# A change to a kernel

A Trainium2 kernel in raw Bass. Each change is traced through the code before it is run; then its result is given, and at the end why.

## The inputs

From the reference program:

~~~python
kernel_name = 'mk_adj_resnorm_d1_adj_r2_20b569'
_drawn_inputs = setup_inputs
def setup_inputs(seed: int=0):
    np.random.seed(seed)
    _w = jnp.asarray
    def _rec_inputs():
        import jax
        import jax.numpy as jnp
        _gk = jax.random.key(seed)
        x = 0.0002141 + 1 * jax.random.normal(jax.random.fold_in(_gk, 1), (8192, 128), jnp.float32)
        _a = jax.random.bernoulli(jax.random.fold_in(_gk, 2), 0.000976562, (8192, 8192))
        _a = jnp.logical_or(_a, jnp.swapaxes(_a, -1, -2))
        _a = jnp.logical_or(_a, jnp.eye(8192, dtype=bool))
        adj = _a.astype(jnp.int32)
        return (x, adj)
    x, adj = _rec_inputs()
    def _L0_gnn_setup():
        import jax, jax.numpy as jnp
        import numpy as np
        N, IN_DIM, OUT_DIM, K = (3072, 128, 32, 4)
        NEG_SLOPE = 0.2
        key = jax.random.key(seed)
        k1, k2, k3, k4 = jax.random.split(key, 4)
        h = jax.random.normal(k1, (N, IN_DIM), dtype=jnp.float32)
        adj = jax.random.randint(k2, (N, N), 0, 2, dtype=jnp.int32)
        W = jax.random.normal(k3, (OUT_DIM * K, IN_DIM), dtype=jnp.float32) * (1.414 / np.sqrt(IN_DIM))
        a = jax.random.normal(k4, (K, 2 * OUT_DIM), dtype=jnp.float32) * (1.414 / np.sqrt(OUT_DIM))
        return {'h': h, 'adj': adj, 'W': W, 'a': a}
    _L0_gnn_all = _L0_gnn_setup()
    _L0_gnn_in = {k: v for k, v in _L0_gnn_all.items() if k in ('W', 'a')}
    del _L0_gnn_all
    return {'x': x, 'adj': adj, 'L0_gnn_W': _L0_gnn_in['W'], 'L0_gnn_a': _L0_gnn_in['a']}
def setup_inputs(seed=0):
    import zlib
    import numpy as np
    out = dict(_drawn_inputs(seed))
    spreads = {}
    factors = {}
    for name, (base, spread) in spreads.items():
        noise = np.random.default_rng([zlib.crc32(name.encode()), seed]).standard_normal(out[name].shape)
        drawn = base * np.exp(spread * noise) if base else spread * noise
        out[name] = jnp.asarray(drawn.astype(out[name].dtype))
    for name, factor in factors.items():
        out[name] = (out[name] * factor).astype(out[name].dtype)
    return out
~~~

## The kernel

This version passes the check below. Lines that stand in the diff are not repeated here, as marked.

~~~python
from contextlib import ExitStack
import concourse.bass as bass
# ... lines 3 to 8 stand in the diff
    P = 128
    N, D_IN = x.shape
    HEADS, D_OUT = a.shape[0], a.shape[1] // 2
    D_ALL = HEADS * D_OUT
    SLOPE, EPS = 0.2, 1e-5
# ... lines 14 to 30 stand in the diff
    CH = BC + FC
    CHUNKS = IB * HEADS
# ... lines 33 to 42 stand in the diff
            return ctx.enter_context(nc.sbuf_tensor(name, shape, dt))
        def sem(name):
            return ctx.enter_context(nc.semaphore(name))
# ... lines 46 to 67 stand in the diff
        alpha = sb("alpha", [P, JB, HEADS], fp32)
        beta = sb("beta", [P, JB, HEADS], fp32)
        d_part = sb("d_part", [P, HEADS], fp32)
        d_max = sb("d_max", [P, HEADS], fp32)
        wh_part = sb("wh_part", [P, 2 * XT], fp32)
        wh_big = sb("wh_big", [P, 2], fp32)
# ... lines 74 to 82 stand in the diff
        rden = sb("rden", [P, IB, HEADS], fp32)
        stats = sb("stats", [P, IB, 6], fp32)
        mv = sb("mv", [P, IB, 2], fp32)
        rstd = sb("rstd", [P, IB], fp32)
        eps_t = sb("eps_t", [P, 1], fp32)
        half_t = sb("half_t", [P, IB], fp32)
# ... lines 89 to 100 stand in the diff
        xT_psum = sem("xT_psum")
        xT_copied = sem("xT_copied")
        wT_psum = sem("wT_psum")
        proj_set = sem("proj_set")
        wh_psum = sem("wh_psum")
        wh_copied = sem("wh_copied")
        s_copied = sem("s_copied")
        s_stored = sem("s_stored")
        s_loaded = [sem(f"s_loaded{n}") for n in range(2)]
        d_part_set = sem("d_part_set")
        d_max_set = sem("d_max_set")
        args_set = sem("args_set")
        exps_set = sem("exps_set")
# ... lines 114 to 134 stand in the diff
        res_loaded = sem("res_loaded")
        var_set = sem("var_set")
        rstd_set = sem("rstd_set")
        y_set = sem("y_set")
        stored = sem("stored")
# ... lines 140 to 149 stand in the diff
        def _(sync):
            sync.sem_inc(stored, 16 * LEAD)
            sync.sem_inc(s_stored, 16 * LEAD)
            sync.dma_start(w_sb, W[:, :]).then_inc(w_loaded, 16)
            sync.wait_ge(consts_set, 1)
            for h in range(HEADS):
                for side in range(2):
                    sync.dma_start(a_blk[h * D_OUT:(h + 1) * D_OUT, side * HEADS + h:side * HEADS + h + 1],
                                   a[h:h + 1, side * D_OUT:(side + 1) * D_OUT].rearrange("o n -> n o")
                                   ).then_inc(w_loaded, 16)
# ... lines 160 to 166 stand in the diff
            x_tile(0, 0, False)
            x_tile(1, 1, False)
            with sync.Fori(0, XT // 2 - 1) as u:
                t = 2 * u
                for n in range(2):
                    x_tile(t + n + 2, n, True)
                    s_store(t + n, n)
            for n in range(2):
                s_store(XT - 2 + n, n)
            sync.wait_ge(s_stored, 16 * done(XT))
# ... lines 177 to 192 stand in the diff
                group(g, 1)
# ... lines 194 to 206 stand in the diff
            nc.gpsimd.memset(half_t[:, :], -0.5)
            nc.gpsimd.memset(identb[:, :], 0.0)
            nc.gpsimd.memset(identf, 0.0).then_inc(consts_set, 1)
            pool.wait_ge(consts_set, 1)
            nc.gpsimd.affine_select(out=identb[:, :], in_=identb[:, :], compare_op=ALU.not_equal, fill=1.0,
                                    base=0, pattern=[[-1, P]], channel_multiplier=1).then_inc(consts_set, 1)
            nc.gpsimd.affine_select(out=identf, in_=identf, compare_op=ALU.not_equal, fill=1.0,
                                    base=0, pattern=[[-1, P]], channel_multiplier=1).then_inc(consts_set, 1)
            pool.wait_ge(d_part_set, 1)
            nc.gpsimd.partition_all_reduce(d_max[:, :], d_part[:, :], P, bass.bass_isa.ReduceOp.max).then_inc(d_max_set, 1)
            pool.wait_ge(d_part_set, 2)
            nc.gpsimd.partition_all_reduce(wh_big[:, 1:2], wh_big[:, 0:1], P, bass.bass_isa.ReduceOp.max).then_inc(d_max_set, 1)
            with pool.Fori(0, JB // TJ // NW) as u:
                m = NW * u
                for n in range(NW):
# ... lines 222 to 262 stand in the diff
            with act.Fori(0, XT // 2) as u:
                t = 2 * u
                for n in range(2):
                    act.wait_ge(xT_psum, t + n + 1)
                    if n == 0:
                        act.wait_ge(wh_psum, done(t))
                    nc.scalar.copy(xT[:, n], tr[n][:, :]).then_inc(xT_copied, 1)
                for n in range(2):
                    act.wait_ge(wh_psum, done(t + n + 1))
                    act.wait_ge(s_stored, 16 * done(t))
                    nc.scalar.copy(s_row[:, n], sp[n][0:HEADS, :]).then_inc(s_copied, 1)
            act.wait_ge(args_set, 1)
            nc.scalar.activation(Bv[:, :, :], Bv[:, :, :], ACT.Exp)
            nc.scalar.activation(Fv[:, :, :], Fv[:, :, :], ACT.Exp, scale=SLOPE)
            nc.scalar.activation(alpha[:, :, :], alpha[:, :, :], ACT.Exp)
            nc.scalar.activation(beta[:, :, :], beta[:, :, :], ACT.Exp).then_inc(exps_set, 1)
            with act.Fori(0, JB // TJ // NW) as u:
                m = NW * u
                for part, ready in ((0, wide_set), (1, rest1_set), (2, rest2_set)):
                    for n in range(NW):
                        act.wait_ge(ready, m + n + 1)
                        blk = bass.ds((m + n) * TJ, TJ)
                        last = nc.scalar.copy(G[:, blk, :, part, :], wide[n][:, :, :, 0])
                        if part == 0:
# ... lines 287 to 308 stand in the diff
                for b in range(BANKS // 2, BANKS):
                    n_ch = chunks_of(b)
# ... lines 311 to 319 stand in the diff
                group(g, 1)
                group(g + 1, 0)
            group(GROUPS - 1, 1)
            take_sums(GROUPS - 1)
        @block.vector
        def _(dve):
            links = [0]
            def link(ins):
# ... lines 328 to 334 stand in the diff
                for n in range(2):
                    dve.wait_ge(wh_psum, done(t + n + 1))
                    for half in range(2):
                        src = acc[2 * n + half][:, 0:2 * PC].rearrange("p (b c) -> p b c", b=2)
                        blk = bass.ds((t + n) * IB + 2 * half, 2)
                        nc.vector.tensor_copy(Wh[:, blk, :], src[:, :, 0:D_ALL])
                        nc.vector.tensor_reduce(wh_part[:, bass.ds(2 * (t + n) + half, 1)], src[:, :, 0:D_ALL], AX.XY,
                                                ALU.max, apply_absolute_value=True)
                        nc.vector.tensor_copy(sd[:, blk, :], src[:, :, D_ALL:PC]).then_inc(wh_copied, 1)
            dve.wait_ge(wh_copied, done(2 * XT))
            s_c, d_c = sd[:, :, 0:HEADS], sd[:, :, HEADS:2 * HEADS]
            nc.vector.tensor_reduce(d_part[:, :], d_c.rearrange("p j h -> p h j"), AX.X, ALU.max).then_inc(d_part_set, 1)
            dve.wait_ge(dve_chain, link(nc.vector.tensor_reduce(wh_big[:, 0:1], wh_part[:, :], AX.X, ALU.max)))
            nc.vector.tensor_scalar(wh_big[:, 0:1], wh_big[:, 0:1], 1.0, None, ALU.max).then_inc(d_part_set, 1)
            dve.wait_ge(d_max_set, 1)
            D_b = d_max[:, :].unsqueeze(1).to_broadcast([P, JB, HEADS])
            nc.vector.tensor_tensor(Bv[:, :, :], d_c, D_b, ALU.subtract)
            nc.vector.tensor_tensor(Fv[:, :, :], d_c, D_b, ALU.subtract)
            dve.wait_ge(dve_chain, link(nc.vector.tensor_tensor(alpha[:, :, :], s_c, D_b, ALU.add)))
            dve.wait_ge(dve_chain, link(nc.vector.scalar_tensor_tensor(
                beta[:, :, :], alpha[:, :, :], SLOPE, alpha[:, :, :], ALU.mult, ALU.max)))
            zs = late[:, 0:JB * HEADS].rearrange("p (j h) -> p j h", h=HEADS)
            dve.wait_ge(dve_chain, link(nc.vector.tensor_tensor(zs, alpha[:, :, :], beta[:, :, :], ALU.subtract)))
            dve.wait_ge(dve_chain, link(nc.vector.scalar_tensor_tensor(
                beta[:, :, :], alpha[:, :, :], SLOPE, beta[:, :, :], ALU.mult, ALU.subtract)))
            dve.wait_ge(dve_chain, link(nc.vector.tensor_scalar(d_steep, d_neg, STEEP, None, ALU.mult)))
            nc.vector.tensor_scalar(d_neg, d_neg, -1.0, None, ALU.mult)
            nc.vector.tensor_copy(alpha[:, :, :], zs).then_inc(args_set, 1)
            dve.wait_ge(d_max_set, 2)
            dve.wait_ge(dve_chain, link(nc.vector.tensor_scalar(
                sigma[:, 0:1].bitcast(i32), wh_big[:, 1:2].bitcast(i32), EXPONENT_BITS, None, ALU.bitwise_and)))
# ... lines 366 to 372 stand in the diff
                for k, v in enumerate((Bv, Fv)):
                    vb = v[:, blk, :]
                    nc.vector.tensor_copy(wide[n][:, :, :, k, D_OUT], vb)
                    last = nc.vector.tensor_tensor(wide[n][:, :, :, k, 0:D_OUT], wh,
                                                   vb.unsqueeze(3).to_broadcast([P, TJ, HEADS, D_OUT]), ALU.mult)
                last.then_inc(wide_set, 1)
            dve.wait_ge(args_set, 1)
            with dve.Fori(0, JB // TJ // NW) as u:
                m = NW * u
                for n in range(NW):
                    dve.wait_ge(part_set, done(3 * m - NW + n + 1))
                    weigh(m, n)
                for n in range(NW):
                    dve.wait_ge(part_set, done(3 * m + n + 1))
                    blk = bass.ds((m + n) * TJ, TJ)
                    for t in range(TJ):
                        last = nc.vector.scalar_tensor_tensor(
                            F[:, (m + n) * TJ + t, :, 1, :], wide[n][:, t, :, 1], sigma[:, 0:1],
                            F[:, (m + n) * TJ + t, :, 0, :], ALU.mult, ALU.subtract)
# ... lines 392 to 428 stand in the diff
                    return v.rearrange("p b h -> p (b h)").unsqueeze(2).to_broadcast([P, CHUNKS, width])
                top, low = acc_sb[:, :, 0:HC], acc_sb[:, :, BC:BC + HC]
# ... lines 431 to 497 stand in the diff
                group(g, 1)
                group(g + 1, 0)
            group(GROUPS - 1, 1, last=True)
            take_sums(GROUPS - 1)
            for _ in finish(GROUPS - 1):
# ... lines 503 to 510 stand in the diff
            nc.tensor.matmul(sp[0][:, P:PC], w_sb, a_blk[:, :], start=True, stop=True).then_inc(wT_psum, 1)
            pe.wait_ge(proj_set, 1)
            with pe.Fori(0, XT // 2) as u:
                t = 2 * u
                for n in range(2):
                    pe.wait_ge(x_loaded[n], 8 * t + 16)
                    pe.wait_ge(xT_copied, done(t))
                    for b in range(IB):
                        last = nc.tensor.transpose(tr[n][:, b * P:(b + 1) * P], xr[:, n, b], identf)
                    last.then_inc(xT_psum, 1)
                for n in range(2):
                    pe.wait_ge(xT_copied, done(t + n + 1))
                    if n == 0:
                        pe.wait_ge(wh_copied, done(2 * t))
                        pe.wait_ge(s_copied, done(t))
                    for b in range(IB):
                        nc.tensor.matmul(acc[2 * n + b // 2][:, (b % 2) * PC:(b % 2 + 1) * PC],
# ... lines 528 to 585 stand in the diff
                for b in range(BANKS):
                    nc.tensor.matmul(acc[b][:, USED:USED + 2], identb[:, :], zeros[:, :], start=True, stop=False,
                                     skip_group_check=True)
            def close_sums():
                for b in range(BANKS):
# ... lines 591 to 614 stand in the diff
    import concourse.bacc as bacc
    from concourse.bass_utils import run_bass_kernel_spmd
    nc = bacc.Bacc("TRN2", target_bir_lowering=False, num_devices=1)
    arrays, args = {}, []
    for name in _INS:
        v = np.ascontiguousarray(inputs[name])
        arrays[f"in_{name}"] = v
        args.append(nc.dram_tensor(f"in_{name}", v.shape, mybir.dt.from_np(v.dtype), kind="ExternalInput").ap())
    shape = inputs["x"].shape
    args.append(nc.dram_tensor("out", shape, mybir.dt.float32, kind="ExternalOutput").ap())
    gat_layernorm(nc, *args)
    r = run_bass_kernel_spmd(nc, [arrays], core_ids=[0])
    return r.results[0]["out"]
~~~

## The check

Each version is built for the chip and then run in the instruction-level simulator with its race detector on. The run must end, and the outputs must be finite and agree with the reference within bounds. A version can fail by a data race, a semaphore race, a deadlock, NaN or inf, wrong values, a read of memory that it has not written, or a refusal by the build. The simulator fills memory that was never written with NaN and refuses most reads of bytes that still belong to an earlier tile.

## Change 1, to the kernel above

~~~diff
--- before.py
+++ after.py
@@ -3,6 +3,7 @@
 from concourse import mybir
 def gat_layernorm(nc, x, adj, W, a, out):
     fp32, bf16, fp16, i32 = mybir.dt.float32, mybir.dt.bfloat16, mybir.dt.float16, mybir.dt.int32
+    u8, i8, fp8 = mybir.dt.uint8, mybir.dt.int8, mybir.dt.float8e4
     ALU = mybir.AluOpType
     ACT = mybir.ActivationFunctionType
     AX = mybir.AxisListType
@@ -14,17 +15,21 @@
     STEEP = 2.0 ** 40
     EXPONENT_BITS = 0x7F800000
     TINY = 1e-37
-    IB = 4
+    ONES = 0x01010101
+    U, E = 2, 2
+    IB = U * E
     ROWS = IB * P
     GROUPS = N // ROWS
+    QUADS = N // ROWS
     JB = N // P
     TJ = 4
     NW = 4
-    OCT = 8
-    OCTS = JB // OCT
     XT = N // ROWS
-    NB = 4
-    NM = 2 * NB
+    NA = 4
+    N8 = 2
+    NS = 4
+    NL = 2
+    WORDS = ROWS * IB // 4
     HC = D_OUT + 1
     BP, FP = 3, 2
     BC, FC = BP * HC, FP * HC
@@ -33,10 +38,10 @@
     PER_BANK = 512 // CH
     BANKS = -(-CHUNKS // PER_BANK)
     USED = PER_BANK * CH
-    ACT_HEADS = 3
-    POOL_HEAD = 0
-    DVE_HEAD = 3
     PC = D_ALL + 2 * HEADS
+    DVE_TILES = [(n, 3) for n in range(IB)] + [(3, 2), (3, 1)]
+    POOL_TILES = []
+    ACT_TILES = [(n, h) for n in range(IB) for h in range(HEADS) if (n, h) not in DVE_TILES + POOL_TILES]
     ctx = ExitStack()
     with ctx:
         def sb(name, shape, dt):
@@ -46,22 +51,23 @@
         G_words = sb("G", [P, JB, HEADS * BC], bf16)
         G = G_words[:, :, :].rearrange("p j (h s c) -> p j h s c", h=HEADS, s=BP)
         F = sb("F", [P, JB, HEADS, FP, HC], fp16)
-        M = sb("M", [P, JB, HEADS, FP, HC], fp16)
         s_all = sb("s_all", [P, 2, HEADS, ROWS], fp32)
-        adj_t = sb("adj_t", [P, 2, IB, OCT * P], bf16)
-        mask = sb("mask", [P, NM, ROWS], bf16)
-        step = sb("step", [P, NB, ACT_HEADS, ROWS], bf16)
-        T = sb("T", [P, NB, HEADS, ROWS], bf16)
+        adj_t = sb("adj_t", [P, NA, IB, ROWS], i32)
+        edge = sb("edge", [P, N8, IB, ROWS], i8)
+        step = sb("step", [P, NS, HEADS, WORDS], i32)
+        rest = sb("rest", [P, NL, HEADS, WORDS], i32)
         xr = sb("xr", [P, 2, IB, D_IN], fp32)
         res, y = xr[:, 0], xr[:, 1]
-        T_words = T[:, :, :, :].rearrange("p n h r -> p (n h r)").bitcast(fp32)
-        w_sb, identf, proj = T_words[:, 0:D_IN], T_words[:, D_IN:D_IN + P], T_words[:, D_IN + P:D_IN + P + PC]
+        edge16 = edge[:, :, :, :].bitcast(bf16)
+        step_u8, step_f8, rest_f8 = (
+            t[:, :, :, :].bitcast(dt).rearrange("p n h (u i e) -> p n h u i e", u=U, e=E)
+            for t, dt in ((step, u8), (step, fp8), (rest, fp8)))
+        S_words = step[:, :, :, :].rearrange("p n h w -> p (n h w)").bitcast(fp32)
+        w_sb, identf, proj = S_words[:, 0:D_IN], S_words[:, D_IN:D_IN + P], S_words[:, D_IN + P:D_IN + P + PC]
         a_blk = sb("a_blk", [P, 2 * HEADS], fp32)
         identb = sb("identb", [P, P], bf16)
         zeros = sb("zeros", [P, 2], bf16)
-        d_act = sb("d_act", [P, OCT, ACT_HEADS], fp32)
-        d_dve = sb("d_dve", [P, OCT], fp32)
-        s_row = T_words[0:HEADS, D_IN + P + PC:D_IN + P + PC + 2 * ROWS].rearrange("p (n r) -> p n r", n=2)
+        s_row = S_words[0:HEADS, D_IN + P + PC:D_IN + P + PC + 2 * ROWS].rearrange("p (n r) -> p n r", n=2)
         sd = sb("sd", [P, JB, 2 * HEADS], fp32)
         d_steep, d_neg = sd[:, :, 0:HEADS], sd[:, :, HEADS:2 * HEADS]
         Bv, Fv = (s_all[:, 1, h, 0:JB * HEADS].rearrange("p (j h) -> p j h", h=HEADS) for h in range(2))
@@ -74,9 +80,9 @@
         sigma = sb("sigma", [P, 2], fp32)
         late = sb("late", [P, CHUNKS * CH], fp32)
         WIDE = TJ * HEADS * 2 * HC
-        in_T = D_IN + P + PC + 2 * ROWS
+        in_S = D_IN + P + PC + 2 * ROWS
         wide = [part.rearrange("p (t h k c) -> p t h k c", t=TJ, h=HEADS, k=2)
-                for start, words in ((0, late), (in_T, T_words))
+                for start, words in ((0, late), (in_S, S_words))
                 for part in (words[:, start + n * WIDE:start + (n + 1) * WIDE] for n in range(NW // 2))]
         xT = late[:, 0:2 * ROWS].rearrange("p (n r) -> p n r", n=2)
         acc_sb = late[:, :].rearrange("p (k c) -> p k c", c=CH)
@@ -89,12 +95,15 @@
         Wh = G_words[:, :, :].bitcast(fp32)[:, :, 0:D_ALL]
         bank = [ctx.enter_context(nc.psum_tensor(f"bank{n}", [P, 512], fp32)) for n in range(8)]
         acc, tr, sp = bank[0:BANKS], bank[BANKS:8], bank[BANKS - 2:BANKS]
-        trb = [t[:, :].bitcast(bf16) for t in tr]
+        edgeT16 = [t[:, :].bitcast(bf16).rearrange("p (u i) -> p u i", u=U) for t in tr]
+        edgeT = [t[:, :].bitcast(i32).unsqueeze(1).to_broadcast([P, HEADS, WORDS]) for t in tr]
         sT = nc.dram_tensor("sT_scratch", [HEADS, N], fp32, kind="Internal").ap()
-        x_v = x.rearrange("(t b p) f -> t p b f", b=IB, p=P)
-        o_v = out.rearrange("(t b p) f -> t p b f", b=IB, p=P)
-        adj_v = adj.rearrange("(g b p) (c n) -> g c p b n", b=IB, p=P, n=OCT * P)
+        x_v = x.rearrange("(t u p e) f -> t p u e f", u=U, p=P, e=E)
+        o_v = out.rearrange("(t u p e) f -> t p u e f", u=U, p=P, e=E)
+        adj_v = adj.rearrange("(g u p e) (q n) -> g q p u e n", u=U, p=P, e=E, n=ROWS)
         sT_v = sT.rearrange("h (t n) -> t h n", n=ROWS)
+        def blocks(t):
+            return t.rearrange("p (u e) f -> p u e f", u=U)
         consts_set = sem("consts_set")
         w_loaded = sem("w_loaded")
         x_loaded = [sem(f"x_loaded{n}") for n in range(2)]
@@ -114,21 +123,18 @@
         wide_set = sem("wide_set")
         part_set = sem("part_set")
         f_set = sem("f_set")
-        m_set = sem("m_set")
         rest1_set = sem("rest1_set")
         rest2_set = sem("rest2_set")
-        adj_loaded = [sem(f"adj_loaded{n}") for n in range(2)]
+        adj_loaded = [sem(f"adj_loaded{n}") for n in range(NA)]
+        edge_set = sem("edge_set")
         transposed = sem("transposed")
-        mask_set = sem("mask_set")
-        step_pool_set = sem("step_pool_set")
+        act_compared = sem("act_compared")
+        dve_compared = sem("dve_compared")
+        pool_compared = sem("pool_compared")
         step_set = sem("step_set")
-        d_act_set = sem("d_act_set")
-        d_dve_set = sem("d_dve_set")
-        T_dve = sem("T_dve")
-        T_act = sem("T_act")
-        T_pool = sem("T_pool")
-        early_done = sem("early_done")
-        block_done = sem("block_done")
+        step_taken = sem("step_taken")
+        rest_set = sem("rest_set")
+        rest_done = sem("rest_done")
         acc_done = sem("acc_done")
         acc_dve = sem("acc_dve")
         acc_act = sem("acc_act")
@@ -140,10 +146,12 @@
         dve_chain = sem("dve_chain")
         def chunks_of(b):
             return min(PER_BANK, CHUNKS - b * PER_BANK)
-        def counts(eng, q, n):
-            return [q + k + 1 if isinstance(q, int) else eng.snap(q + k + 1) for k in range(n)]
+        def quad_no(g, q):
+            return g * QUADS + q
+        def at(eng, n):
+            return n if isinstance(n, int) else eng.snap(n)
         block = ctx.enter_context(nc.Block())
-        LEAD = NB
+        LEAD = 4
         def done(n):
             return n + LEAD
         @block.sync
@@ -160,7 +168,7 @@
             def x_tile(t, n, waits):
                 if waits:
                     sync.wait_ge(xT_psum, t - 1)
-                sync.dma_start(xr[:, n], x_v[t]).then_inc(x_loaded[n], 16)
+                sync.dma_start(blocks(xr[:, n]), x_v[t]).then_inc(x_loaded[n], 16)
             def s_store(t, n):
                 sync.wait_ge(s_copied, done(t + 1))
                 sync.dma_start(sT_v[t], s_row[:, n]).then_inc(s_stored, 16)
@@ -177,16 +185,24 @@
             def load_s(g, n):
                 src = sT_v[g].unsqueeze(0).to_broadcast([P, HEADS, ROWS])
                 sync.dma_start(s_all[:, n], src).then_inc(s_loaded[n], 16)
+            def load_adj(g, q):
+                sync.wait_ge(edge_set, done(at(sync, quad_no(g, q) - NA + 1)))
+                for u in range(U):
+                    sync.dma_start(adj_t[:, q % NA, u * E:(u + 1) * E], adj_v[g, q, :, u]).then_inc(adj_loaded[q % NA], 16)
+            CLOSED = 13
+            def group(g, n, first=False, last=False):
+                for q in range(QUADS):
+                    load_adj(g, q)
+                    if q == CLOSED:
+                        if first:
+                            sync.wait_ge(part_set, done(3 * (JB // TJ)))
+                        else:
+                            sync.wait_ge(y_set, done(g))
+                            sync.dma_start(o_v[g - 1], blocks(y)).then_inc(stored, 16)
+                        if not last:
+                            load_s(g + 1, 1 - n)
+                        sync.dma_start(blocks(res), x_v[g]).then_inc(res_loaded, 16)
             load_s(0, 0)
-            def group(g, n, first=False, last=False):
-                if not first:
-                    sync.wait_ge(y_set, done(g))
-                    sync.dma_start(o_v[g - 1], y).then_inc(stored, 16)
-                else:
-                    sync.wait_ge(part_set, done(3 * (JB // TJ)))
-                if not last:
-                    load_s(g + 1, 1 - n)
-                sync.dma_start(res, x_v[g]).then_inc(res_loaded, 16)
             group(0, 0, first=True)
             with sync.Fori(0, GROUPS // 2 - 1) as u:
                 g = 2 * u + 1
@@ -194,13 +210,11 @@
                 group(g + 1, 0)
             group(GROUPS - 1, 1, last=True)
             sync.wait_ge(y_set, done(GROUPS))
-            sync.dma_start(o_v[GROUPS - 1], y).then_inc(stored, 16)
+            sync.dma_start(o_v[GROUPS - 1], blocks(y)).then_inc(stored, 16)
             sync.wait_ge(stored, 16 * done(GROUPS))
         @block.gpsimd
         def _(pool):
-            pool.sem_inc(T_pool, LEAD)
-            for n in range(2):
-                nc.gpsimd.dma_start(adj_t[:, n], adj_v[0, n]).then_inc(adj_loaded[n], 16)
+            pool.sem_inc(edge_set, LEAD)
             nc.gpsimd.memset(a_blk[:, :], 0.0)
             nc.gpsimd.memset(zeros[:, :], 0.0)
             nc.gpsimd.memset(eps_t[:, :], EPS)
@@ -222,41 +236,38 @@
                     pool.wait_ge(part_set, done(3 * m + NW + n + 1))
                     nc.gpsimd.tensor_tensor(wide[n][:, :, :, 0], wide[n][:, :, :, 0], G[:, bass.ds((m + n) * TJ, TJ), :, 1, :],
                                             ALU.subtract).then_inc(rest2_set, 1)
-            def load_tile(g, c, t, n):
-                pool.wait_ge(transposed, (t - 1) * OCT)
-                nc.gpsimd.dma_start(adj_t[:, n], adj_v[g, c]).then_inc(adj_loaded[n], 16)
+            def take_edges(k):
+                pool.wait_ge(adj_loaded[k % NA], 16 * U * (k // NA + 1))
+                if k >= N8:
+                    pool.wait_ge(transposed, k - N8 + 1)
+                nc.gpsimd.tensor_scalar(edge[:, k % N8], adj_t[:, k % NA], 1.0, -1.0, ALU.min, ALU.max).then_inc(edge_set, 1)
             def inverse_deviation(g):
                 pool.wait_ge(var_set, g + 1)
                 nc.gpsimd.tensor_tensor(rstd[:, :], mv[:, :, 1], half_t[:, :], ALU.pow).then_inc(rstd_set, 1)
-            def octet(g, o, half, load=True, next_group=False, rstd_of=None):
-                if load:
-                    g_next, o_next = (g + 1, 0) if next_group else (g, o + 1)
-                    load_tile(g_next, o_next, g * OCTS + o + 1, 1 - half)
-                nth = counts(pool, g * JB + o * OCT, OCT)
-                for k in range(OCT):
-                    pool.wait_ge(mask_set, nth[k])
-                    pool.wait_ge(early_done, nth[k])
-                    pool.wait_ge(step_pool_set, nth[k])
-                    nc.gpsimd.tensor_tensor(T[:, k % NB, POOL_HEAD], step[:, k % NB, POOL_HEAD], mask[:, k % NM],
-                                            ALU.mult).then_inc(T_pool, 1)
-                    if k == 1 and rstd_of is not None:
-                        inverse_deviation(rstd_of)
-            def group(g, first=False, last=False):
-                octet(g, 0, 0, load=not first)
-                octet(g, 1, 1, rstd_of=None if first else g - 1)
-                with pool.Fori(1, OCTS // 2 - 1) as u:
-                    for half in range(2):
-                        octet(g, 2 * u + half, half)
-                octet(g, OCTS - 2, 0)
-                octet(g, OCTS - 1, 1, load=not last, next_group=True)
-            group(0, first=True)
-            with pool.Fori(1, GROUPS - 1) as g:
-                group(g)
-            group(GROUPS - 1, last=True)
+            for k in range(N8):
+                take_edges(k)
+            for g in range(GROUPS):
+                if POOL_TILES:
+                    pool.wait_ge(s_loaded[g % 2], 16 * (g // 2 + 1))
+                for q in range(QUADS):
+                    k = quad_no(g, q)
+                    if POOL_TILES:
+                        if k >= NS:
+                            pool.wait_ge(rest_done, k - NS + 1)
+                        for n, h in POOL_TILES:
+                            last = nc.gpsimd.tensor_scalar(step_u8[:, k % NS, h, n // E, :, n % E], s_all[:, g % 2, h],
+                                                           d_neg[:, q * IB + n, h:h + 1], None, ALU.is_ge)
+                        last.then_inc(pool_compared, 1)
+                    if k + N8 < GROUPS * QUADS:
+                        if DVE_TILES:
+                            pool.wait_ge(dve_compared, k + 1)
+                        take_edges(k + N8)
+                    if q == 9 and g > 0:
+                        inverse_deviation(g - 1)
             inverse_deviation(GROUPS - 1)
         @block.scalar
         def _(act):
-            for ready in (step_set, part_set, xT_copied, s_copied, acc_act):
+            for ready in (part_set, xT_copied, s_copied, acc_act):
                 act.sem_inc(ready, LEAD)
             act.wait_ge(wT_psum, 1)
             nc.scalar.copy(proj, sp[0][:, 0:PC]).then_inc(proj_set, 1)
@@ -287,22 +298,8 @@
                             last = nc.scalar.activation(F[:, blk, :, 0, :], wide[n][:, :, :, 1], ACT.Copy,
                                                         scale=sigma[:, 0:1])
                         last.then_inc(part_set, 1)
-            def octet(g, o, n, after_first=None):
-                nth = counts(act, g * JB + o * OCT, OCT)
-                act.wait_ge(step_set, nth[0] + (LEAD - 1))
-                nc.scalar.copy(d_act[:, :, :], d_steep[:, bass.ds(o * OCT, OCT), 0:ACT_HEADS]).then_inc(d_act_set, 1)
-                act.wait_ge(d_act_set, g * OCTS + o + 1)
-                for k in range(OCT):
-                    act.wait_ge(T_act, nth[k])
-                    act.wait_ge(T_pool, nth[k])
-                    for h in range(ACT_HEADS):
-                        last = nc.scalar.activation(step[:, k % NB, h], s_all[:, n, h], ACT.Sigmoid, scale=STEEP,
-                                                    bias=d_act[:, k, h:h + 1])
-                        if h == POOL_HEAD:
-                            last.then_inc(step_pool_set, 1)
-                    last.then_inc(step_set, 1)
-                    if k == 0 and after_first is not None:
-                        take_sums(after_first)
+            act.wait_ge(part_set, done(3 * (JB // TJ)))
+            act.wait_ge(f_set, JB // TJ)
             def take_sums(g):
                 act.wait_ge(acc_done, g + 1)
                 act.wait_ge(y_set, done(g))
@@ -311,9 +308,15 @@
                     nc.scalar.copy(late[:, b * USED:b * USED + n_ch * CH], acc[b][:, 0:n_ch * CH]).then_inc(acc_act, 1)
             def group(g, n, first=False):
                 act.wait_ge(s_loaded[n], 8 * (g + 2 - n))
-                octet(g, 0, n, None if first else g - 1)
-                with act.Fori(1, OCTS) as o:
-                    octet(g, o, n)
+                for q in range(QUADS):
+                    if not first or q >= NS:
+                        act.wait_ge(rest_done, at(act, quad_no(g, q) - NS + 1))
+                    for b, h in ACT_TILES:
+                        last = nc.scalar.activation(step_u8[:, q % NS, h, b // E, :, b % E], s_all[:, n, h], ACT.Sigmoid,
+                                                    scale=STEEP, bias=d_steep[:, q * IB + b, h:h + 1])
+                    last.then_inc(act_compared, 1)
+                    if q == 1 and not first:
+                        take_sums(g - 1)
             group(0, 0, first=True)
             with act.Fori(0, GROUPS // 2 - 1) as u:
                 g = 2 * u + 1
@@ -328,7 +331,7 @@
                 links[0] += 1
                 ins.then_inc(dve_chain, 1)
                 return links[0]
-            for ready in (T_act, T_dve, wh_copied, acc_dve, y_set):
+            for ready in (wh_copied, acc_dve, y_set):
                 dve.sem_inc(ready, LEAD)
             with dve.Fori(0, XT // 2) as u:
                 t = 2 * u
@@ -366,7 +369,7 @@
             dve.wait_ge(dve_chain, link(nc.vector.tensor_scalar(sigma[:, 1:2], sigma[:, 0:1], 2.0 ** -14, None, ALU.mult)))
             dve.wait_ge(dve_chain, link(nc.vector.reciprocal(sigma[:, 0:1], sigma[:, 1:2])))
             dve.wait_ge(exps_set, 1)
-            nc.vector.tensor_scalar(beta[:, :, :], beta[:, :, :], sigma[:, 1:2], -1.0, ALU.mult, ALU.mult)
+            nc.vector.tensor_scalar(beta[:, :, :], beta[:, :, :], sigma[:, 1:2], None, ALU.mult)
             def weigh(m, n):
                 blk = bass.ds((m + n) * TJ, TJ)
                 wh = Wh[:, blk, :].rearrange("p j (h c) -> p j h c", h=HEADS)
@@ -392,37 +395,42 @@
                     last.then_inc(f_set, 1)
                     nc.vector.tensor_tensor(wide[n][:, :, :, 0], wide[n][:, :, :, 0], G[:, blk, :, 0, :],
                                             ALU.subtract).then_inc(rest1_set, 1)
+            dve.wait_ge(part_set, done(3 * (JB // TJ)))
             dve.wait_ge(f_set, JB // TJ)
-            nc.vector.tensor_scalar(M[:, :, :, :, :], F[:, :, :, :, :], -1.0, None, ALU.mult).then_inc(m_set, 1)
-            dve.wait_ge(part_set, done(3 * (JB // TJ)))
-            def take_mask(k, nth):
+            def compare(g, q, n, waits=True):
+                if DVE_TILES:
+                    if q == 0:
+                        dve.wait_ge(s_loaded[n], 8 * (g + 2 - n))
+                    if waits:
+                        dve.wait_ge(rest_done, at(dve, quad_no(g, q) - NS + 1))
+                    for b, h in DVE_TILES:
+                        last = nc.vector.tensor_scalar(step_u8[:, q % NS, h, b // E, :, b % E], s_all[:, n, h],
+                                                       d_neg[:, q * IB + b, h:h + 1], None, ALU.is_ge)
+                    last.then_inc(dve_compared, 1)
+            def take_step(g, q):
+                nth = at(dve, quad_no(g, q) + 1)
                 dve.wait_ge(transposed, nth)
-                nc.vector.tensor_scalar(mask[:, k % NM], trb[k % 2][:, 0:ROWS], 0.0, None,
-                                        ALU.not_equal).then_inc(mask_set, 1)
-            def octet(g, o, n, ahead=True):
-                nth = counts(dve, g * JB + o * OCT, OCT + 1)
-                dve.wait_ge(T_dve, nth[0] + (LEAD - 1))
-                nc.vector.tensor_copy(d_dve[:, :], d_neg[:, bass.ds(o * OCT, OCT), DVE_HEAD]).then_inc(d_dve_set, 1)
-                dve.wait_ge(d_dve_set, g * OCTS + o + 1)
-                for k in range(OCT):
-                    b = k % NB
-                    dve.wait_ge(mask_set, nth[k])
-                    dve.wait_ge(early_done, nth[k])
-                    nc.vector.scalar_tensor_tensor(T[:, b, DVE_HEAD], s_all[:, n, DVE_HEAD], d_dve[:, k:k + 1],
-                                                   mask[:, k % NM], ALU.is_ge, ALU.mult).then_inc(T_dve, 1)
-                    if k + 1 < OCT or ahead:
-                        take_mask(k + 1, nth[k + 1])
-                    dve.wait_ge(block_done, nth[k])
-                    dve.wait_ge(step_set, nth[k] + LEAD)
-                    nc.vector.tensor_tensor(T[:, b, POOL_HEAD + 1:ACT_HEADS], step[:, b, POOL_HEAD + 1:],
-                                            mask[:, k % NM].unsqueeze(1).to_broadcast([P, ACT_HEADS - 1, ROWS]),
-                                            ALU.mult).then_inc(T_act, 1)
-                    yield
+                dve.wait_ge(act_compared, nth)
+                if POOL_TILES:
+                    dve.wait_ge(pool_compared, nth)
+                if DVE_TILES:
+                    dve.wait_ge(dve_compared, nth)
+                nc.vector.tensor_tensor(step[:, q % NS], step[:, q % NS], edgeT[q % 2],
+                                        ALU.bitwise_and).then_inc(step_set, 1)
+            def take_rest(g, q, waits=True):
+                nth = at(dve, quad_no(g, q) + 1)
+                dve.wait_ge(step_set, nth)
+                if waits:
+                    dve.wait_ge(rest_done, at(dve, quad_no(g, q) - NL + 1))
+                nc.vector.scalar_tensor_tensor(rest[:, q % NL], step[:, q % NS], ONES, edgeT[q % 2],
+                                               ALU.bitwise_xor, ALU.bitwise_and).then_inc(rest_set, 1)
+            CHAIN0, CHAIN_STEP = links[0], 10
             def finish(g):
                 got = [0]
-                def wait_last(ins):
+                def then(ins):
                     got[0] += 1
                     ins.then_inc(dve_chain, 1)
+                def wait_last():
                     dve.wait_ge(dve_chain, CHAIN0 + g * CHAIN_STEP + got[0])
                 rows = bass.ds(g * IB, IB)
                 def per_row(v, width):
@@ -431,67 +439,76 @@
                 dve.wait_ge(acc_act, done((g + 1) * (BANKS - BANKS // 2)))
                 dve.wait_ge(acc_dve, done((g + 1) * (BANKS // 2)))
                 nc.vector.tensor_tensor(low, low, acc_sb[:, :, BC + HC:CH], ALU.add)
-                wait_last(nc.vector.tensor_tensor(top, top, acc_sb[:, :, HC:2 * HC], ALU.add))
-                yield
-                wait_last(nc.vector.tensor_tensor(top, top, acc_sb[:, :, 2 * HC:BC], ALU.add))
-                yield
+                then(nc.vector.tensor_tensor(top, top, acc_sb[:, :, HC:2 * HC], ALU.add))
+                yield
+                wait_last()
+                then(nc.vector.tensor_tensor(top, top, acc_sb[:, :, 2 * HC:BC], ALU.add))
+                yield
+                wait_last()
                 nc.vector.tensor_tensor(low, low, per_row(beta[:, rows, :], HC), ALU.mult)
-                wait_last(nc.vector.tensor_tensor(top, top, per_row(alpha[:, rows, :], HC), ALU.mult))
-                yield
-                wait_last(nc.vector.tensor_tensor(top, top, low, ALU.add))
-                yield
-                wait_last(nc.vector.tensor_scalar(rden[:, :, :], top[:, :, D_OUT].rearrange("p (b h) -> p b h", h=HEADS),
-                                                  TINY, None, ALU.max))
-                wait_last(nc.vector.reciprocal(rden[:, :, :], rden[:, :, :]))
+                then(nc.vector.tensor_tensor(top, top, per_row(alpha[:, rows, :], HC), ALU.mult))
+                yield
+                wait_last()
+                then(nc.vector.tensor_tensor(top, top, low, ALU.add))
+                yield
+                wait_last()
+                then(nc.vector.tensor_scalar(rden[:, :, :], top[:, :, D_OUT].rearrange("p (b h) -> p b h", h=HEADS),
+                                             TINY, None, ALU.max))
+                yield
+                wait_last()
+                then(nc.vector.reciprocal(rden[:, :, :], rden[:, :, :]))
+                yield
+                wait_last()
                 dve.wait_ge(stored, 16 * done(g))
-                wait_last(nc.vector.tensor_tensor(y.rearrange("p b (h c) -> p (b h) c", h=HEADS), top[:, :, 0:D_OUT],
-                                                  per_row(rden[:, :, :], D_OUT), ALU.mult))
-                yield
+                then(nc.vector.tensor_tensor(y.rearrange("p b (h c) -> p (b h) c", h=HEADS), top[:, :, 0:D_OUT],
+                                             per_row(rden[:, :, :], D_OUT), ALU.mult))
+                yield
+                wait_last()
                 dve.wait_ge(res_loaded, 16 * g + 16)
-                wait_last(nc.vector.tensor_tensor(y, y, res, ALU.add))
-                yield
+                then(nc.vector.tensor_tensor(y, y, res, ALU.add))
+                yield
+                wait_last()
                 for b in range(IB):
                     last = nc.vector.bn_stats(stats[:, b], y[:, b])
-                wait_last(last)
+                then(last)
+                wait_last()
                 yield
                 for b in range(IB):
                     last = nc.vector.bn_aggr(mv[:, b], stats[:, b])
-                wait_last(last)
+                then(last)
+                yield
+                wait_last()
+                assert got[0] == CHAIN_STEP
                 nc.vector.tensor_scalar(mv[:, :, 1], mv[:, :, 1], EPS, None, ALU.add).then_inc(var_set, 1)
-                yield
-                yield
+                for _ in range(4):
+                    yield
                 dve.wait_ge(rstd_set, g + 1)
                 for b in range(IB):
                     last = nc.vector.tensor_scalar(y[:, b], y[:, b], mv[:, b, 0:1], rstd[:, b:b + 1],
                                                    ALU.subtract, ALU.mult)
                 last.then_inc(y_set, 1)
-            CHAIN0, CHAIN_STEP = links[0], 10
             def take_sums(g):
                 dve.wait_ge(acc_done, g + 1)
                 for b in range(BANKS // 2):
                     nc.vector.tensor_copy(late[:, b * USED:(b + 1) * USED], acc[b][:, 0:USED]).then_inc(acc_dve, 1)
             def group(g, n, first=False, last=False):
-                dve.wait_ge(s_loaded[n], 8 * (g + 2 - n))
-                steps = octet(g, 0, n)
-                next(steps)
-                if first:
-                    for _ in steps:
-                        pass
-                else:
-                    take_sums(g - 1)
-                    closing = finish(g - 1)
-                    for steps in (steps, octet(g, 1, n)):
-                        for _ in steps:
-                            next(closing, None)
-                    for _ in closing:
-                        pass
-                with dve.Fori(1 if first else 2, OCTS - last) as o:
-                    for _ in octet(g, o, n):
-                        pass
-                if last:
-                    for _ in octet(g, OCTS - 1, n, ahead=False):
-                        pass
-            take_mask(0, 1)
+                closing = iter(()) if first else finish(g - 1)
+                for q in range(QUADS):
+                    take_step(g, q)
+                    if q + 1 < QUADS:
+                        compare(g, q + 1, n, waits=not first or q + 1 >= NS)
+                    elif not last:
+                        compare(g + 1, 0, 1 - n)
+                    if q == 0 and not first:
+                        take_sums(g - 1)
+                    elif q > 0:
+                        next(closing, None)
+                    take_rest(g, q, waits=not first or q >= NL)
+                    if q > 0:
+                        next(closing, None)
+                for _ in closing:
+                    pass
+            compare(0, 0, 0, waits=False)
             group(0, 0, first=True)
             with dve.Fori(0, GROUPS // 2 - 1) as u:
                 g = 2 * u + 1
@@ -503,8 +520,7 @@
                 pass
         @block.tensor
         def _(pe):
-            for ready in (early_done, block_done, wh_psum):
-                pe.sem_inc(ready, LEAD)
+            pe.sem_inc(wh_psum, LEAD)
             pe.wait_ge(consts_set, 3)
             pe.wait_ge(w_loaded, 16 * (1 + 2 * HEADS))
             nc.tensor.transpose(sp[0][:, 0:P], w_sb, identf)
@@ -528,58 +544,23 @@
                                          xT[:, n, b * P:(b + 1) * P], proj, start=True, stop=True)
                     nc.tensor.matmul(sp[n][0:HEADS, :], proj[:, D_ALL:D_ALL + HEADS], xT[:, n],
                                      start=True, stop=True).then_inc(wh_psum, 1)
-            def transpose_block(pair, half, k, nth=None):
-                b = k % 2
-                pair, half = (pair + 1, 0) if half and k >= OCT else (pair, half + k // OCT)
-                if k % OCT == 0:
-                    pe.wait_ge(adj_loaded[half], 16 * pair + 16)
-                if nth is not None:
-                    pe.wait_ge(mask_set, nth[k - 2])
-                for r in range(IB):
-                    last = nc.tensor.transpose(trb[b][:, r * P:(r + 1) * P],
-                                               adj_t[:, half, r, k % OCT * P:(k % OCT + 1) * P], identb[:, :])
+            def transpose_edges(q):
+                for u in range(U):
+                    for b in range(IB):
+                        last = nc.tensor.transpose(edgeT16[q % 2][:, u, b * P:(b + 1) * P],
+                                                   edge16[:, q % N8, b, u * P:(u + 1) * P], identb[:, :])
                 last.then_inc(transposed, 1)
-            G_flat = G_words[:, :, :].rearrange("p j c -> p (j c)")
-            F_flat = F[:, :, :, :, :].rearrange("p j h s c -> p (j h s c)")
-            M_flat = M[:, :, :, :, :].rearrange("p j h s c -> p (j h s c)")
-            def chunk(r, h):
-                n = r * HEADS + h
-                return acc[n // PER_BANK], n % PER_BANK * CH
-            def add_block(g_at, f_at, k, nth):
-                b = k % NB
-                def add(lhsT, flat, start, width, dst):
-                    return nc.tensor.matmul(dst, lhsT, flat[:, bass.ds(start, width)], start=False, stop=False,
-                                            skip_group_check=True)
-                pe.wait_ge(mask_set, nth[k])
-                for r in range(IB):
-                    h = 0
-                    while h < HEADS:
-                        bank_h, col = chunk(r, h)
-                        n = min(HEADS - h, PER_BANK - col // CH)
-                        dst = bank_h[:, col:col + n * CH].rearrange("p (n c) -> p n c", c=CH)[:, :, BC:CH]
-                        add(mask[:, k % NM, r * P:(r + 1) * P], M_flat, f_at + (k * HEADS + h) * FC, n * FC, dst)
-                        h += n
-                for heads, ready, free in (([DVE_HEAD], T_dve, None), ([POOL_HEAD], T_pool, early_done),
-                                           (range(POOL_HEAD + 1, ACT_HEADS), T_act, block_done)):
-                    pe.wait_ge(ready, nth[k] + LEAD)
-                    for h in heads:
-                        for flat, at, width, first in ((G_flat, g_at, BC, 0), (F_flat, f_at, FC, BC)):
-                            for r in range(IB):
-                                bank_h, col = chunk(r, h)
-                                last = add(T[:, b, h, r * P:(r + 1) * P], flat, at + (k * HEADS + h) * width, width,
-                                           bank_h[:, col + first:col + first + width])
-                    if free is not None:
-                        last.then_inc(free, 1)
-            def octet(g, u, half, ahead=True):
-                o, pair = 2 * u + half, g * (OCTS // 2) + u
-                nth = counts(pe, g * JB + o * OCT, OCT)
-                g_at, f_at = o * (OCT * HEADS * BC), o * (OCT * HEADS * FC)
-                if not isinstance(o, int):
-                    g_at, f_at = pe.snap(g_at), pe.snap(f_at)
-                for k in range(OCT):
-                    if k + 2 < OCT or ahead:
-                        transpose_block(pair, half, k + 2, nth)
-                    add_block(g_at, f_at, k, nth)
+            def add_quad(q, matrix, values, width, first):
+                for n in range(IB):
+                    for h in range(HEADS):
+                        for b in range(IB):
+                            c = b * HEADS + h
+                            col = c % PER_BANK * CH + first
+                            last = nc.tensor.matmul(acc[c // PER_BANK][:, col:col + width],
+                                                    matrix[:, h, n // E, b * P:(b + 1) * P, n % E],
+                                                    values[:, q * IB + n, h].rearrange("p s c -> p (s c)"),
+                                                    start=False, stop=False, skip_group_check=True)
+                return last
             def open_sums(g):
                 pe.wait_ge(acc_dve, done(g * (BANKS // 2)))
                 pe.wait_ge(acc_act, done(g * (BANKS - BANKS // 2)))
@@ -591,24 +572,30 @@
                     last = nc.tensor.matmul(acc[b][:, USED:USED + 2], identb[:, :], zeros[:, :], start=False, stop=True,
                                             skip_group_check=True)
                 last.then_inc(acc_done, 1)
-            pe.wait_ge(m_set, 1)
-            pe.wait_ge(part_set, done(3 * (JB // TJ)))
+            def group(g, last=False):
+                open_sums(g)
+                for q in range(QUADS):
+                    k = quad_no(g, q)
+                    pe.wait_ge(step_set, at(pe, k + 1))
+                    pe.sem_inc(step_taken, 1)
+                    add_quad(q, step_f8[:, q % NS], G, BC, 0)
+                    pe.wait_ge(rest_set, at(pe, k + 1))
+                    if q + 2 < QUADS or not last:
+                        pe.wait_ge(edge_set, done(at(pe, k + 3)))
+                        transpose_edges(q + 2)
+                    else:
+                        pe.sem_inc(step_taken, 1)
+                    add_quad(q, rest_f8[:, q % NL], F, FC, BC).then_inc(rest_done, 1)
+                close_sums()
             pe.wait_ge(s_copied, done(XT))
             for k in range(2):
-                transpose_block(0, 0, k)
+                pe.wait_ge(edge_set, done(k + 1))
+                transpose_edges(k)
+            pe.wait_ge(part_set, done(3 * (JB // TJ)))
+            pe.wait_ge(f_set, JB // TJ)
             with pe.Fori(0, GROUPS - 1) as g:
-                open_sums(g)
-                with pe.Fori(0, OCTS // 2) as u:
-                    for half in range(2):
-                        octet(g, u, half)
-                close_sums()
-            open_sums(GROUPS - 1)
-            with pe.Fori(0, OCTS // 2 - 1) as u:
-                for half in range(2):
-                    octet(GROUPS - 1, u, half)
-            for half in range(2):
-                octet(GROUPS - 1, OCTS // 2 - 1, half, ahead=half == 0)
-            close_sums()
+                group(g)
+            group(GROUPS - 1, last=True)
 _INS = ["x", "adj", "L0_gnn_W", "L0_gnn_a"]
 def kernel(**inputs):
     import numpy as np
~~~

### Trace

1. Hunks in order.
 - New dtypes u8, i8, fp8. Constants: IB = U*E = 4, QUADS = 16, NA = 4, N8 = 2, NS = 4, NL = 2, WORDS = 512.
 - Tile lists: DVE has (n,3), (3,2), (3,1); Pool has none; ACT has the other ten.
 - Buffers: M, mask, T, d_act, d_dve go; `edge` and `rest` come; `adj_t` and `step` change. The setup aliases move from T to `step`.
 - Views: banks 6 and 7 are seen as bf16 and as i32; x, out and adj get a (u p e) row order.
 - Semaphores: mask, early and block counters go; edge_set, the compared counters, step_taken, rest_set and rest_done come.
 - Sync loads adj and closes a group at quad 13. Pool makes edges. ACT compares into bytes. DVE compares, ANDs, forms `rest` and steps `finish`. beta loses its -1. PE transposes edge pairs and multiplies fp8 by G and F.

2. Space. In bytes per partition: G 50688, F 33792, s_all 16384, adj_t 32768, edge 4096, step 32768, rest 16384, xr 4096, which is 190976. The same large set before was 192000 with M, mask and T. d_act and d_dve also go. The total shrinks.

3. Do the aliases in `step` fit, and are they dead before reuse? S_words has 4*4*512 = 8192 words. in_S = 128+128+136+1024 = 1416, and two wide parts of 1056 end at 3528. ACT and DVE both wait `part_set, done(3 * (JB // TJ))` and `f_set, JB // TJ` before the first compare. Those cover the last reads of wide. proj and s_row are read earlier, under s_copied and the s_stored waits. Closed.

4. Layout. adj_t[p, (u e), n] holds row g*512+u*256+2p+e. edge keeps a byte per column; edge16 pairs columns 2p', 2p'+1. `edge16[:, q % N8, b, u * P:(u + 1) * P]` transposes to partition p', position b*128+p, halfword [u]. As bytes of the bank: u*1024 + i*2 + e'. step_u8 "(u i e)" with i = 512 gives the same index. Source tile n = (u, e') is node q*512+u*256+2p'+e', and x_v uses the same order, so sd, G, F block q*IB+n agree. s_all columns follow xT columns b*128+p, the same i. out and res use the same view. Consistent.

5. Is the arithmetic the same? Before: G·(step·mask) plus F·(step·mask) − F·mask, the second with beta times -1. Now F takes mask·(1−step), and `sigma[:, 1:2], None, ALU.mult` drops the -1. Signs agree. (s AND e) XOR ones, AND e, gives e AND NOT s per byte. A byte 1 read as float8e4 is a small subnormal, the same factor in both products and in the denominator column, so the ratio cancels; self loops keep denominators nonzero against TINY.

6. Operands. `edgeT` is the only PSUM input of each DVE op, which the Trainium skill's PSUM page requires; outputs are SBUF. The pair patterns 0x0001, 0x0100, 0x0101 as bf16 include a subnormal; that page says transposes write the input dtype uncast, and unit-step even runs on word boundaries land each element at its own place, which holds here. ONES = 0x01010101 needs 25 bits, so fp32 could not hold it. The page on DVE scalar operands says an immediate in raw-bit mode is a raw 32-bit pattern. How the builder encodes it for `scalar_tensor_tensor` is not printed; a residual risk. Pool touches no PSUM. The adj load on sync is i32 to i32, with no cast, as HWDGE needs.

7. Edge pipeline. Sync, tile k: edge_set >= 4+(k-3); k = 0..3 need at most 4, met by `pool.sem_inc(edge_set, LEAD)`; k = 4 needs 5, tile 0 converted. Pool tile k waits 32*(k//4+1): both DMAs of the slot, and the next use of the slot is issued only after conversion, so no increment substitutes for another. Pool tile k, from 2, waits transposed >= k-1, so tile k-2 is out of the edge slot. PE at k waits edge_set 4+k+3, meaning tile k+2 exists. Closed.

8. Banks 6, 7. Can the transpose of q+2 overwrite what DVE reads? PE waits `rest_set` k+1 first; take_rest(k) follows take_step(k) and is the last reader of edgeT[q%2]. Concurrent DVE reads use the other bank. QUADS is even, so parity carries across groups.

9. step and rest slots. The compare of tile k waits rest_done >= k-3, so PE has finished tile k-4 in both products; the increment sits on the last F matmul, and matmuls complete in order. take_rest(k) waits rest_done >= k-1. First group: quads 0..3 and 0..1 use fresh slots. take_step waits transposed, act_compared and dve_compared at k+1. ACT writes (2,1) at even bytes and DVE (3,1) at odd bytes of one run: interleaved but disjoint addresses.

10. Can the closing deadlock? Group g, q = 0: DVE take_step, compare(1), take_sums(g-1) on acc_done. PE reached it, since quads 0 and 1 of g were transposed in g-1 at q = 14, 15. ACT at q = 1 compares, then takes sums. PE's open_sums then passes. finish has 14 yields: two `next` per quad from q = 1, so var_set is on the 11th (q = 6), and the rstd wait on the 15th (q = 8). Pool reaches `q == 9` after dve_compared for quad 9, done at DVE q = 8 before that `next`; take_edges(11) needs transposed for quad 9, done by PE at q = 7 after rest_set(7), already issued. Pool therefore supplies rstd. Sync at quad 13 waits y_set, set at q = 8, with tiles to 13 already issued. Closed.

11. Buffers at 13. load_s(g+1, 1-n) overwrites the slot of g-1: y_set for g-1 follows acc_done, so ACT and DVE compares are finished. In group 0 the part_set wait frees Bv and Fv. s_loaded targets 8*(g+2-n): 16, 16, 32, 32, right. res is reloaded after finish(g-1); y is rewritten in group g+1 after stored >= 16*done(g), issued at quad 13 of g.

12. Chain. `then` is called ten times: three top updates, top+low, rden, reciprocal, y, y+res, stats, aggr. That equals CHAIN_STEP, so the assert holds. low's unsignalled add precedes a signalled one, and the following wait sits before its reader. In the last group, `finish` runs on after take_sums, and Pool's final inverse_deviation answers it. step_taken has no waiter and does no harm.

13. Weighing. No ordering hole or cycle was found. The riskiest new access is the rewrite of banks 6 and 7 by the transpose of q+2, closed by `pe.wait_ge(rest_set, at(pe, k + 1))`. What remains open is the ONES immediate, exact preservation of tiny bf16 patterns, and fp8 against fp16 operands; any of these would give wrong values or a refusal. The forecast is a pass.

Verdict before the run: it passes the check (chance of passing: 76 in 100).

### Result

The version passed the check.

## Why change 1 passed

A near version failed with a data race:

~~~text
RaceCondition: Single-core race (core 0)
WRITE(step) without proper synchronization with prior op READ(step) which is DVE instruction #270, but this WRITE is only synchronized with DVE instructions through #263.
Prior Instruction I-3406 : DVE TensorScalarPtr wait:S[step_set]>=1 out=[dt.int32@rest_set:[[4096, 128], [1, 2048]]] in=[dt.int32@step_set:[[8192, 128], [1, 2048]], 16843009, dt.int32@bank6_set:[[512, 128], [0, 4], [1, 512]]] op0=AluOpType.bitwise_xor reverse0=False op1=AluOpType.bitwise_and reverse1=False apply_transpose=False is_tensor_scalar_addr=False is_scalar_tensor_tensor=True is_tensor_tensor_scan=False negate_second_output=False  update:S[rest_set]++1
[cut]
~~~

From that version to this one (the hunks that bear on the fault; 4 others are left out):

~~~diff
--- before.py
+++ after.py
@@ -312,5 +311,5 @@
                 for q in range(QUADS):
                     if not first or q >= NS:
-                        act.wait_ge(step_done, at(act, quad_no(g, q) - NS + 1))
+                        act.wait_ge(rest_done, at(act, quad_no(g, q) - NS + 1))
                     for b, h in ACT_TILES:
                         last = nc.scalar.activation(step_u8[:, q % NS, h, b // E, :, b % E], s_all[:, n, h], ACT.Sigmoid,
@@ -404,5 +403,5 @@
                         dve.wait_ge(s_loaded[n], 8 * (g + 2 - n))
                     if waits:
-                        dve.wait_ge(step_done, at(dve, quad_no(g, q) - NS + 1))
+                        dve.wait_ge(rest_done, at(dve, quad_no(g, q) - NS + 1))
                     for b, h in DVE_TILES:
                         last = nc.vector.tensor_scalar(step_u8[:, q % NS, h, b // E, :, b % E], s_all[:, n, h],
@@ -562,5 +561,5 @@
                                                     values[:, q * IB + n, h].rearrange("p s c -> p (s c)"),
                                                     start=False, stop=False, skip_group_check=True)
-                last.then_inc(free, 1)
+                return last
             def open_sums(g):
                 pe.wait_ge(acc_dve, done(g * (BANKS // 2)))
@@ -580,5 +579,5 @@
                     pe.wait_ge(step_set, at(pe, k + 1))
                     pe.sem_inc(step_taken, 1)
-                    add_quad(q, step_f8[:, q % NS], G, BC, 0, step_done)
+                    add_quad(q, step_f8[:, q % NS], G, BC, 0)
                     pe.wait_ge(rest_set, at(pe, k + 1))
                     if q + 2 < QUADS or not last:
@@ -587,5 +586,5 @@
                     else:
                         pe.sem_inc(step_taken, 1)
-                    add_quad(q, rest_f8[:, q % NL], F, FC, BC, rest_done)
+                    add_quad(q, rest_f8[:, q % NL], F, FC, BC).then_inc(rest_done, 1)
                 close_sums()
             pe.wait_ge(s_copied, done(XT))
~~~

The tightest place is the reuse of a `step` slot. Quad k's slot has two readers: PE's G product, and DVE's `take_rest`, which reads `step[:, q % NS]` after `take_step`. With NS = 4, ACT overwrites it for quad k+4.

In this version ACT waits `rest_done`, at k+1 for quad k+4. PE increments it on the last F matmul, and PE reaches those matmuls only after `pe.wait_ge(rest_set, at(pe, k + 1))`. `rest_set` is raised by the `take_rest` instruction itself, so the wait covers both readers.

The near version waited on `step_done`, raised after the G product alone. That product needs only `step_set`, so it orders nothing after `take_rest`. The message names the prior reader: a DVE TensorScalarPtr that waits `step_set` >= 1, reads `step` and bank6 and updates `rest_set`, which is `take_rest` of quad 0. The writer is cut; it is likely ACT's `Sigmoid` compare for quad 4, since step_done >= 1 says nothing of that read.

The rule comes from the code and the message: a compute engine may rewrite a slot only after waits or explicit drains that cover every reader. The four hunks left out of the diff are not judged here. Behaviour on a chip was not run.

The trace in hindsight. The forecast was right. Step 9 decided it: the compare waits `rest_done` >= k-3, incremented on the last F matmul. It speaks of "both products" and does not name DVE's read in `take_rest` as the second reader of the slot; step 8's `rest_set` wait supplies that link, but there it is applied to banks 6 and 7. Step 13 ranks those banks as riskiest; the near version broke at `step` instead.

Left as guesses were the ONES encoding, the tiny bf16 patterns and fp8 against fp16 operands. The message prints the immediate as 16843009, which is 0x01010101, and the pass settles all three for the build and the simulator only.

To carry over. When a buffer slot gains a second reader on another engine, check that the signal freeing the slot comes after both reads, not merely after the matmul that also reads it.
